# Moving the final turn-back and output quarters from after the pipeline into its last peeled turn, on two pairs of PSUM banks

A Trainium2 kernel in raw Bass, reviewed for correctness before it was run.

## The reference

~~~python
import numpy as np
import jax
import jax.numpy as jnp
def _softmax(x, axis=-1):
    return jax.nn.softmax(x, axis=axis)
def _gelu(x):
    return jax.nn.gelu(x, approximate=True)
def _silu(x):
    return jax.nn.silu(x)
def _sigmoid(x):
    return jax.nn.sigmoid(x)
def _layernorm(x, axis=-1, eps=1e-05):
    m = jnp.mean(x, axis=axis, keepdims=True)
    v = jnp.var(x, axis=axis, keepdims=True)
    return (x - m) / jnp.sqrt(v + eps)
def _scatter_add(tgt, idx, src, axis=0):
    return tgt.at[idx].add(src)
def _segment_sum(src, seg, n):
    return jax.ops.segment_sum(src, seg, n)
kernel_name = 'mk_flamingo_gated_d1_seqx_r8_b5b1f0'
def setup_inputs(seed: int=0):
    np.random.seed(seed)
    _w = jnp.asarray
    def _rec_inputs():
        import jax
        import jax.numpy as jnp
        _rk = jax.random.key(seed)
        x = -0.0003929 + 0.9999 * jax.random.normal(jax.random.fold_in(_rk, 1), (16, 128, 128), jnp.float32)
        _lenS = 128 - jax.random.randint(jax.random.fold_in(_rk, 7), (16,), 0, max(1, 128 // 4) + 1, jnp.int32)
        _lenS2 = 128 - jax.random.randint(jax.random.fold_in(_rk, 8), (16,), 0, max(1, 128 // 4) + 1, jnp.int32)
        _ctx_1024P = jax.random.normal(jax.random.fold_in(_rk, 11), (16, 16, 128), jnp.float32)
        _ctx_1024c = jax.random.dirichlet(jax.random.fold_in(_rk, 511), 0.3 * jnp.ones((16,), jnp.float32), (16, 128))
        _ctx_1024t = jnp.einsum('bsk,bkd->bsd', _ctx_1024c, _ctx_1024P)
        _ctx_1024t = _ctx_1024t * jax.lax.rsqrt(jnp.mean(jnp.square(_ctx_1024t)) + 1e-12) * 0.953939
        ctx_1024 = 2.81802e-05 + 1.00001 * (_ctx_1024t + 0.3 * jax.random.normal(jax.random.fold_in(_rk, 611), (16, 128, 128), jnp.float32))
        _g = jax.random.normal(jax.random.fold_in(_rk, 9001), (2, 1), jnp.float32)
        _g = jnp.sign(_g) * jnp.maximum(jnp.abs(_g), 1.0) + (_g == 0) * 1.0
        g_xattn = _g[0]
        g_ffn = _g[1]
        return (x, ctx_1024, g_xattn, g_ffn)
    x, ctx_1024, g_xattn, g_ffn = _rec_inputs()
    def _L0_xattn_setup():
        import jax, jax.numpy as jnp
        import numpy as np
        import math
        D_MODEL = 128
        NUM_HEADS = 16
        BATCH, SEQ = (4, 512)
        key = jax.random.key(seed)
        ks = jax.random.split(key, 7)
        s = 1.0 / math.sqrt(D_MODEL)
        return {'query': jax.random.normal(ks[0], (BATCH, SEQ, D_MODEL), jnp.float32), 'value': jax.random.normal(ks[1], (BATCH, SEQ, D_MODEL), jnp.float32), 'Wq': jax.random.normal(ks[2], (D_MODEL, D_MODEL), jnp.float32) * s, 'bq': jax.random.normal(ks[3], (D_MODEL,), jnp.float32) * s, 'qk_b': jnp.zeros((D_MODEL,), jnp.float32), 'Wv': jax.random.normal(ks[4], (D_MODEL, D_MODEL), jnp.float32) * s, 'bv': jax.random.normal(ks[5], (D_MODEL,), jnp.float32) * s}
    _L0_xattn_all = _L0_xattn_setup()
    _L0_xattn_in = {k: v for k, v in _L0_xattn_all.items() if k in ('Wq', 'bq', 'qk_b', 'Wv', 'bv')}
    del _L0_xattn_all
    def _L0_ffn_setup():
        import jax, jax.numpy as jnp
        import numpy as np
        DIM = 128
        DEPTH = 6
        HEADS = 16
        DIM_HEAD = 64
        WINDOW = 32
        INNER = HEADS * DIM_HEAD
        DIM_INNER = int(DIM * 4 * 2 / 3)
        QK_SCALE = 8.0
        def shift_tokens(t):
            a, s = jnp.split(t, 2, -1)
            s = jnp.pad(s, ((0, 0), (1, 0), (0, 0)))[:, :-1]
            return jnp.concatenate([a, s], -1)
        def l2norm(t):
            return t / jnp.maximum(jnp.linalg.norm(t, axis=-1, keepdims=True), 1e-12)
        def rotate_half(x):
            x1, x2 = jnp.split(x, 2, -1)
            return jnp.concatenate([-x2, x1], -1)
        def rotary_tables(n):
            half = jnp.arange(0, DIM_HEAD, 2, dtype=jnp.float32)
            inv_freq = 1.0 / 10000.0 ** (half / DIM_HEAD)
            t = jnp.arange(n, dtype=jnp.float32)
            freqs = t[:, None] * inv_freq[None, :]
            freqs = jnp.concatenate([freqs, freqs], -1)
            base_scale = (half + 0.4 * DIM_HEAD) / (1.4 * DIM_HEAD)
            power = (t - n // 2) / (WINDOW // 2)
            scale = base_scale[None, :] ** power[:, None]
            scale = jnp.concatenate([scale, scale], -1)
            return (freqs, scale)
        def local_attention(q, k, v):
            b, h, n, d = q.shape
            w = WINDOW
            nw = n // w
            bq = q.reshape(b, h, nw, w, d)
            bk = k.reshape(b, h, nw, w, d)
            bv = v.reshape(b, h, nw, w, d)
            def look(t):
                p = jnp.pad(t, ((0, 0), (0, 0), (1, 0), (0, 0), (0, 0)))
                return jnp.concatenate([p[:, :, :nw], p[:, :, 1:]], axis=3)
            bk2, bv2 = (look(bk), look(bv))
            seq = jnp.arange(n).reshape(nw, w)
            seq_p = jnp.pad(seq, ((1, 0), (0, 0)), constant_values=-1)
            jt = jnp.concatenate([seq_p[:nw], seq_p[1:]], axis=1)
            it = seq[:, :, None]
            jb = jt[:, None, :]
            mask = (it < jb) | (it > jb + w) | (jb == -1)
            sim = jnp.einsum('bhwie,bhwje->bhwij', bq, bk2) * QK_SCALE
            sim = jnp.where(mask, -jnp.finfo(sim.dtype).max, sim)
            attn = jax.nn.softmax(sim, -1)
            out = jnp.einsum('bhwij,bhwje->bhwie', attn, bv2)
            return out.reshape(b, h, n, d)
        def attn_layer(x, Wqkv, qs, ksc, Wo):
            b, n, _ = x.shape
            qkv = x @ Wqkv
            q, k, v = jnp.split(qkv, 3, -1)
            sh = lambda t: t.reshape(b, n, HEADS, DIM_HEAD).transpose(0, 2, 1, 3)
            q, k, v = (sh(q), sh(k), sh(v))
            q = l2norm(q) * qs
            k = l2norm(k) * ksc
            freqs, scale = rotary_tables(n)
            cos, sin = (jnp.cos(freqs), jnp.sin(freqs))
            q = q * cos * scale + rotate_half(q) * sin * scale
            inv = 1.0 / scale
            k = k * cos * inv + rotate_half(k) * sin * inv
            out = local_attention(q, k, v)
            out = out.transpose(0, 2, 1, 3).reshape(b, n, INNER)
            return out @ Wo
        def ffn_layer(x, g, bln, W1, b1, W2, b2):
            mu = x.mean(-1, keepdims=True)
            var = ((x - mu) ** 2).mean(-1, keepdims=True)
            xn = (x - mu) / jnp.sqrt(var + 1e-05) * g + bln
            hg = xn @ W1 + b1
            a, gate = jnp.split(hg, 2, -1)
            return a * jax.nn.gelu(gate, approximate=False) @ W2 + b2
        key = jax.random.key(seed)
        ks = jax.random.split(key, 8)
        B, N = (2, 256)
        init = lambda k, shape: jax.random.normal(k, shape, jnp.float32) * 0.02
        return {'x': jax.random.normal(ks[0], (B, N, DIM), jnp.float32), 'Wqkv': init(ks[1], (DEPTH, DIM, 3 * INNER)), 'q_scale': jnp.ones((DEPTH, DIM_HEAD), jnp.float32), 'k_scale': jnp.ones((DEPTH, DIM_HEAD), jnp.float32), 'Wo': init(ks[2], (DEPTH, INNER, DIM)), 'ln_g': jnp.ones((DEPTH, DIM), jnp.float32), 'ln_b': jnp.zeros((DEPTH, DIM), jnp.float32), 'W1': init(ks[3], (DEPTH, DIM, 2 * DIM_INNER)), 'b1': jnp.zeros((DEPTH, 2 * DIM_INNER), jnp.float32), 'W2': init(ks[4], (DEPTH, DIM_INNER, DIM)), 'b2': jnp.zeros((DEPTH, DIM), jnp.float32)}
    _L0_ffn_all = _L0_ffn_setup()
    _L0_ffn_in = {k: v for k, v in _L0_ffn_all.items() if k in ('Wqkv', 'q_scale', 'k_scale', 'Wo', 'ln_g', 'ln_b', 'W1', 'b1', 'W2', 'b2')}
    del _L0_ffn_all
    return {'x': x, 'ctx_1024': ctx_1024, 'g_xattn': g_xattn, 'g_ffn': g_ffn, 'L0_xattn_Wq': _L0_xattn_in['Wq'], 'L0_xattn_bq': _L0_xattn_in['bq'], 'L0_xattn_qk_b': _L0_xattn_in['qk_b'], 'L0_xattn_Wv': _L0_xattn_in['Wv'], 'L0_xattn_bv': _L0_xattn_in['bv'], 'L0_ffn_Wqkv': _L0_ffn_in['Wqkv'], 'L0_ffn_q_scale': _L0_ffn_in['q_scale'], 'L0_ffn_k_scale': _L0_ffn_in['k_scale'], 'L0_ffn_Wo': _L0_ffn_in['Wo'], 'L0_ffn_ln_g': _L0_ffn_in['ln_g'], 'L0_ffn_ln_b': _L0_ffn_in['ln_b'], 'L0_ffn_W1': _L0_ffn_in['W1'], 'L0_ffn_b1': _L0_ffn_in['b1'], 'L0_ffn_W2': _L0_ffn_in['W2'], 'L0_ffn_b2': _L0_ffn_in['b2']}
def reference(x, ctx_1024, g_xattn, g_ffn, L0_xattn_Wq, L0_xattn_bq, L0_xattn_qk_b, L0_xattn_Wv, L0_xattn_bv, L0_ffn_Wqkv, L0_ffn_q_scale, L0_ffn_k_scale, L0_ffn_Wo, L0_ffn_ln_g, L0_ffn_ln_b, L0_ffn_W1, L0_ffn_b1, L0_ffn_W2, L0_ffn_b2):
    import jax
    import jax.numpy as jnp
    def _L0_xattn_ref(query, value, Wq, bq, qk_b, Wv, bv):
        import jax, jax.numpy as jnp
        import numpy as np
        import math
        D_MODEL = 128
        NUM_HEADS = 16
        BATCH, SEQ = (4, 512)
        q = jnp.einsum('bsd,ed->bse', query, Wq) + bq + qk_b
        v = jnp.einsum('bsd,ed->bse', value, Wv) + bv
        inv_scale = math.sqrt(query.shape[-1] / NUM_HEADS)
        scores = jnp.einsum('bqd,bkd->bqk', q, v) / inv_scale
        attn = jax.nn.softmax(scores, axis=-1)
        return jnp.einsum('bqk,bkd->bqd', attn, v)
    def _L0_ffn_ref(x, Wqkv, q_scale, k_scale, Wo, ln_g, ln_b, W1, b1, W2, b2):
        import jax, jax.numpy as jnp
        import numpy as np
        DIM = 128
        DEPTH = 6
        HEADS = 16
        DIM_HEAD = 64
        WINDOW = 32
        INNER = HEADS * DIM_HEAD
        DIM_INNER = int(DIM * 4 * 2 / 3)
        QK_SCALE = 8.0
        def shift_tokens(t):
            a, s = jnp.split(t, 2, -1)
            s = jnp.pad(s, ((0, 0), (1, 0), (0, 0)))[:, :-1]
            return jnp.concatenate([a, s], -1)
        def l2norm(t):
            return t / jnp.maximum(jnp.linalg.norm(t, axis=-1, keepdims=True), 1e-12)
        def rotate_half(x):
            x1, x2 = jnp.split(x, 2, -1)
            return jnp.concatenate([-x2, x1], -1)
        def rotary_tables(n):
            half = jnp.arange(0, DIM_HEAD, 2, dtype=jnp.float32)
            inv_freq = 1.0 / 10000.0 ** (half / DIM_HEAD)
            t = jnp.arange(n, dtype=jnp.float32)
            freqs = t[:, None] * inv_freq[None, :]
            freqs = jnp.concatenate([freqs, freqs], -1)
            base_scale = (half + 0.4 * DIM_HEAD) / (1.4 * DIM_HEAD)
            power = (t - n // 2) / (WINDOW // 2)
            scale = base_scale[None, :] ** power[:, None]
            scale = jnp.concatenate([scale, scale], -1)
            return (freqs, scale)
        def local_attention(q, k, v):
            b, h, n, d = q.shape
            w = WINDOW
            nw = n // w
            bq = q.reshape(b, h, nw, w, d)
            bk = k.reshape(b, h, nw, w, d)
            bv = v.reshape(b, h, nw, w, d)
            def look(t):
                p = jnp.pad(t, ((0, 0), (0, 0), (1, 0), (0, 0), (0, 0)))
                return jnp.concatenate([p[:, :, :nw], p[:, :, 1:]], axis=3)
            bk2, bv2 = (look(bk), look(bv))
            seq = jnp.arange(n).reshape(nw, w)
            seq_p = jnp.pad(seq, ((1, 0), (0, 0)), constant_values=-1)
            jt = jnp.concatenate([seq_p[:nw], seq_p[1:]], axis=1)
            it = seq[:, :, None]
            jb = jt[:, None, :]
            mask = (it < jb) | (it > jb + w) | (jb == -1)
            sim = jnp.einsum('bhwie,bhwje->bhwij', bq, bk2) * QK_SCALE
            sim = jnp.where(mask, -jnp.finfo(sim.dtype).max, sim)
            attn = jax.nn.softmax(sim, -1)
            out = jnp.einsum('bhwij,bhwje->bhwie', attn, bv2)
            return out.reshape(b, h, n, d)
        def attn_layer(x, Wqkv, qs, ksc, Wo):
            b, n, _ = x.shape
            qkv = x @ Wqkv
            q, k, v = jnp.split(qkv, 3, -1)
            sh = lambda t: t.reshape(b, n, HEADS, DIM_HEAD).transpose(0, 2, 1, 3)
            q, k, v = (sh(q), sh(k), sh(v))
            q = l2norm(q) * qs
            k = l2norm(k) * ksc
            freqs, scale = rotary_tables(n)
            cos, sin = (jnp.cos(freqs), jnp.sin(freqs))
            q = q * cos * scale + rotate_half(q) * sin * scale
            inv = 1.0 / scale
            k = k * cos * inv + rotate_half(k) * sin * inv
            out = local_attention(q, k, v)
            out = out.transpose(0, 2, 1, 3).reshape(b, n, INNER)
            return out @ Wo
        def ffn_layer(x, g, bln, W1, b1, W2, b2):
            mu = x.mean(-1, keepdims=True)
            var = ((x - mu) ** 2).mean(-1, keepdims=True)
            xn = (x - mu) / jnp.sqrt(var + 1e-05) * g + bln
            hg = xn @ W1 + b1
            a, gate = jnp.split(hg, 2, -1)
            return a * jax.nn.gelu(gate, approximate=False) @ W2 + b2
        for i in range(DEPTH):
            x = attn_layer(shift_tokens(x), Wqkv[i], q_scale[i], k_scale[i], Wo[i]) + x
            x = ffn_layer(shift_tokens(x), ln_g[i], ln_b[i], W1[i], b1[i], W2[i], b2[i]) + x
        return x
    x = x + jnp.tanh(g_xattn[0]) * _L0_xattn_ref(_layernorm(x, axis=-1), ctx_1024, L0_xattn_Wq, L0_xattn_bq, L0_xattn_qk_b, L0_xattn_Wv, L0_xattn_bv)
    x = x + jnp.tanh(g_ffn[0]) * _L0_ffn_ref(_layernorm(x, axis=-1), L0_ffn_Wqkv, L0_ffn_q_scale, L0_ffn_k_scale, L0_ffn_Wo, L0_ffn_ln_g, L0_ffn_ln_b, L0_ffn_W1, L0_ffn_b1, L0_ffn_W2, L0_ffn_b2)
    return x
_drawn_inputs = setup_inputs
def setup_inputs(seed=0):
    import zlib
    import numpy as np
    out = dict(_drawn_inputs(seed))
    spreads = {'L0_xattn_qk_b': (0.0, 0.1),
     'L0_ffn_q_scale': (1.0, 0.2),
     'L0_ffn_k_scale': (1.0, 0.599),
     'L0_ffn_ln_g': (1.0, 0.6),
     'L0_ffn_ln_b': (0.0, 0.8),
     'L0_ffn_b1': (0.0, 0.1),
     'L0_ffn_b2': (0.0, 0.1)}
    factors = {}
    for name, (base, spread) in spreads.items():
        noise = np.random.default_rng([zlib.crc32(name.encode()), seed]).standard_normal(out[name].shape)
        drawn = base * np.exp(spread * noise) if base else spread * noise
        out[name] = jnp.asarray(drawn.astype(out[name].dtype))
    for name, factor in factors.items():
        out[name] = (out[name] * factor).astype(out[name].dtype)
    return out
~~~

## The kernel before

This version passed the check below.

Parts that the change does not touch are left out, as marked.

~~~python
import numpy as np
import concourse.bass as bass
from concourse import mybir
from contextlib import ExitStack
L, NB, S, D = 6, 16, 128, 128
N = L * NB
HEADS, DH, WINDOW = 16, 64, 32
INNER = HEADS * DH
DI = int(D * 4 * 2 / 3)
HC = 512 // DH
NCH = 2 * INNER // 512
CHUNK_AT = [0, INNER, 512, INNER + 512, 2 * INNER, 2 * INNER + 512]
QKV = 3 * INNER
BLOCK = -(-(QKV + 2 * DI) // (NB // 2))
W_SPLIT_SIZE = BLOCK * (NB // 2)
KT2 = -(-DI // 128)
DI_ROWS = [min(128, DI - 128 * t) for t in range(KT2)]
VALUE, GATE = 0, 1
UP_TILES = [[(GATE, 0), (GATE, 1)], [(GATE, 2), (VALUE, 2)], [(VALUE, 0), (VALUE, 1)]]
RAW_SLOTS = 4
PAIRS, LAYER_PAIRS = N // 2, NB // 2
LAST = 2
HIGH_LAG, LOW_LAG = 0, 1
START = 16
GB = 4
CROSS_HEADS = 16
NEG = -1e30
SS_SCALE_LOG2 = 20
def program(nc, x, ctxT, Wqkv, Wo, W1, W2, by_feature, every_token, shape_consts, out):
    F32, F32R, BF16 = mybir.dt.float32, mybir.dt.float32r, mybir.dt.bfloat16
    ALU, ACT, AX = mybir.AluOpType, mybir.ActivationFunctionType, mybir.AxisListType.X
    ds = bass.ds
    es = ExitStack()
    def sb(name, shape, dt=F32):
        return es.enter_context(nc.sbuf_tensor(name, shape, dt))
    def sem(name):
        return es.enter_context(nc.semaphore(name))
    with es:
        R = sb("R", [128, NB, S + 1])
# ... lines 40 to 47 left out
        TC = sb("TC", [128, L, 2, DH])
        TS = sb("TS", [128, L, 2, DH])
# ... lines 50 to 52 left out
        F_LNG = 2 * 128 + 3
# ... lines 54 to 77 left out
        P = sb("P", [128, 2, 2, 8, DH])
        PT = sb("PT", [128, 2, 2, 512])
        v = sb("v", [128, 2, INNER])
        vs = sb("vs", [128, 2, INNER])
        OT = sb("OT", [128, INNER // 128, 2, S])
# ... lines 83 to 89 left out
        H = OT[:].rearrange("p k r s -> p (k r) s")
# ... lines 91 to 106 left out
        def bank(name):
            return es.enter_context(nc.psum_tensor("bank_" + name, [128, 512], F32))
        K = [bank(str(k)) for k in range(8)]
        X_, V_, VT_, Q_ = K[0:2], K[2:4], K[4:6], K[6:8]
# ... lines 111 to 114 left out
        SP_SEMS = [vs_full, wo_loaded, w2_loaded, w1_loaded]
# ... lines 116 to 118 left out
        PE_SEMS = (ch_full + v_full + qkT_full + sc_full + PT_full + up_full + [pv_full, Wo_full, xc_full, var_full, y_full])
# ... lines 120 to 123 left out
        DVE_SEMS = (rot_done + ss_done + t2_done + mx_done + sc_out + sum_done + rs_done
# ... lines 125 to 130 left out
        ACT_SEMS = (sq_done + v_ready + q_ready + k_ready + exp_done + PT_ready + OT_ready
# ... lines 132 to 134 left out
        POOL_SEMS = add_done + qk_ready + P_ready + [ss_ready, W_split, xs_split]
# ... lines 136 to 141 left out
        c_sc, c_mx, c_nm, c_exp, c_rc, c_rg, c_pT, c_pTs, c_o, c_x1, c_hn, c_hT = (
            sem(s) for s in ("c_sc", "c_mx", "c_nm", "c_exp", "c_rc", "c_rg", "c_pT", "c_pTs", "c_o", "c_x1", "c_hn", "c_hT"))
        fin_ready, fin_turned = sem("fin_ready"), sem("fin_turned")
        wait_met = sem("wait_met")
        def n_(n):
            return n + START
        def pipeline(eng, step, split_lag=0):
            def peeled(it):
                step(it, lambda lag: 0 <= it - lag < PAIRS, split_lag <= it < split_lag + PAIRS - LAYER_PAIRS)
            first, rest = LAST + 1, split_lag + PAIRS - LAYER_PAIRS
            for it in range(first):
                peeled(it)
            with eng.Fori(0, rest - first) as k:
                step(k + first, lambda lag: True, True)
            with eng.Fori(0, PAIRS - rest) as k:
                step(k + rest, lambda lag: True, False)
            for it in range(PAIRS, PAIRS + LAST):
                peeled(it)
        OF_PAIR = ("Wo", "xc", "up", "down")
        FREED = {"chunk": lambda k: [sq_done[k], rot_done[k], t2_done[k]],
                 "v": lambda k: [v_ready[k]],
                 "turn_qk": lambda k: [k_ready[k // 2] if k % 2 else q_ready[k // 2]],
                 "scores": lambda k: [sc_out[k]],
                 "turn_p": lambda k: [PT_ready[k]],
                 "values": lambda k: [OT_ready[k]],
                 "Wo": lambda k: [res_done],
                 "xc": lambda k: [xf_ready],
                 "up": lambda k: [[gelu_done], [hh_ready], [hh_ready]][k],
                 "down": lambda k: [h_ready]}
        BANK_USERS = [
            [("chunk", 1, 0, 0), ("up", 0, 0, 2), ("v", 1, 0, 0), ("chunk", 1, 1, 0)],
            [("turn_qk", 3, 1, 1), ("turn_qk", 2, 1, 1), ("scores", 1, 1, 1), ("values", 1, 0, 1), ("turn_qk", 2, 0, 0), ("turn_qk", 3, 0, 0)],
            [("chunk", 0, 0, 0), ("turn_p", 0, 0, 1), ("chunk", 2, 0, 0), ("chunk", 3, 1, 0), ("turn_qk", 0, 0, 0), ("v", 0, 1, 0)],
            [("v", 0, 0, 0), ("turn_p", 0, 1, 1), ("values", 0, 1, 1), ("xc", 0, 0, 1)],
            [("turn_qk", 0, 1, 1), ("up", 1, 0, 2), ("down", 0, 0, 2), ("chunk", 0, 1, 0), ("v", 1, 1, 0)],
            [("up", 2, 0, 2), ("turn_p", 1, 1, 1), ("values", 1, 1, 1), ("Wo", 0, 0, 1), ("scores", 0, 0, 0)],
            [("turn_qk", 1, 1, 1), ("turn_p", 1, 0, 1), ("values", 0, 0, 1), ("chunk", 2, 1, 0)],
            [("scores", 0, 1, 1), ("chunk", 3, 0, 0), ("turn_qk", 1, 0, 0), ("scores", 1, 0, 0)]]
        SQUARE_TURNS = [(3, 1, 1), (2, 1, 1), (0, 1, 1), (1, 1, 1), (1, 0, 0), (0, 0, 0), (2, 0, 0), (3, 0, 0)]
        SINE_BACK = [[1, 1], [1, 0], [0, 0], [0, 1]]
        QUERIES_BACK = [[1, 0], [1, 0]]
        KEYS_BACK = [[1, 0], [1, 0]]
# ... lines 184 to 197 left out
        def bank_left(it, kind, k=0, r=0):
# ... lines 199 to 207 left out
            return []
        def column(at, pair, per=1, k=0, rows=slice(0, 128)):
            return fc[rows, ds(pair // LAYER_PAIRS * per + (at + k), 1)]
        def layer(pair):
# ... lines 212 to 229 left out
        N_INPUTS = 5
# ... lines 231 to 234 left out
        PAIR = 2 * GB
# ... lines 236 to 239 left out
        def _(sp):
# ... lines 241 to 261 left out
            def load_out(l):
                if l >= 1:
                    sp.wait_ge(Wo_full, n_(LAYER_PAIRS * l))
                sp.dma_start(WoS[:], Wo[l].rearrange("(k p) n -> p k n", p=128)).then_inc(wo_loaded, 16)
            def load_down(l):
                if l >= 1:
                    sp.wait_ge(y_full, n_(LAYER_PAIRS * l))
                sp.dma_start(W2S[:, 0:KT2 - 1], W2[l, 0:(KT2 - 1) * 128].rearrange("(k p) n -> p k n", p=128)
                             ).then_inc(w2_loaded, 16)
                sp.dma_start(W2S[0:DI_ROWS[-1], KT2 - 1], W2[l, (KT2 - 1) * 128:DI]).then_inc(w2_loaded, 16)
            def place_up(l):
                sp.wait_ge(W_split, (l + 1) * (NB // 2) + START)
                if l >= 1:
                    sp.wait_ge(xf_read, n_(LAYER_PAIRS * l))
                at = l % 2 * W_SPLIT_SIZE + QKV
                for dst, src in ((W1h, Wh), (W1l, Wl)):
# ... lines 278 to 304 left out
            for q in range(4):
                sp.wait_ge(fin_ready, q + 1)
                sp.dma_start(out[4 * q:4 * q + 4].rearrange("b s d -> s b d"),
                             X1[:, 4 * q:4 * q + 4]).then_inc(out_done, 16)
            sp.wait_ge(out_done, 64)
        @block.gpsimd
        def _(pool):
            for s in POOL_SEMS:
                pool.sem_inc(s, START)
            def lower_part(k, block):
                pool.wait_ge(high_ready, k + 1 + START)
                pool.sem_inc(wait_met, 1)
                nc.gpsimd.tensor_tensor(part_block(Wl, k, block), raw_block(block), part_block(Wh, k, block),
                                        ALU.subtract).then_inc(W_split, 1)
            def step(it, on, splitting):
                def x_rest(lag):
                    pair = it - lag
                    pool.wait_ge(xsh_ready, n_(pair) + 1)
                    pool.sem_inc(wait_met, 1)
                    nc.gpsimd.tensor_tensor(xsl[:], shifted_pair(pair), xsh[:], ALU.subtract).then_inc(xs_split, 1)
                def add(c, lag, r):
                    n = (it - lag) * 2 + r
                    pool.wait_ge(rot_done[c], n_(n) + 1)
                    pool.wait_ge(t2_done[c], n_(n) + 1)
                    nc.gpsimd.tensor_tensor(u[:, r, c], u[:, r, c], t2[:, r, c % 2], ALU.add).then_inc(add_done[c], 1)
                def bound_norms(lag, r):
                    n = (it - lag) * 2 + r
                    for c in range(NCH):
                        pool.wait_ge(ss_done[c], n_(n) + 1)
                    pool.wait_ge(ln_done, n_(n) - 1)
                    pool.sem_inc(wait_met, 1)
                    nc.gpsimd.tensor_scalar_max(ssc[:, r], ss[:, r], 1e-24).then_inc(ss_ready, 1)
                def normalise(c, lag, r):
# ... lines 338 to 340 left out
                    nc.gpsimd.tensor_tensor(by_head(u[:, r, c]), by_head(u[:, r, c]),
                                            spread(rn[:, r, HC * c:HC * c + HC], HC, DH), ALU.mult).then_inc(qk_ready[c], 1)
                def divide(e, lag, r):
                    n = (it - lag) * 2 + r
                    pool.wait_ge(rs_done[e], n_(n) + 1)
                    nc.gpsimd.tensor_tensor(P[:, r, e], P[:, r, e], spread(rs[:, r, e], 8, DH),
                                            ALU.mult).then_inc(P_ready[e], 1)
                def split_low():
                    pair = it - LOW_LAG
# ... lines 350 to 402 left out
        def _(act):
# ... lines 404 to 422 left out
            with act.Fori(0, NB // PAIR) as pair:
# ... lines 424 to 446 left out
                for j in range(2):
                    act.wait_ge(c_hT, pair * 2 + j + 1 + START)
                    act.sem_inc(wait_met, 1)
                    for g in range(2):
                        p = slice(64 * g, 64 * g + 64)
                        i = nc.scalar.copy(R[p, ds(pair * PAIR + GB * j, GB), g:g + S],
                                           X_[j][p].rearrange("p (b s) -> p b s", b=GB))
                    i.then_inc(h_ready, GB // 2)
            def step(it, on, splitting):
                def x_parts(lag):
                    pair = it - lag
                    act.wait_ge(h_ready, n_(pair) + 1)
                    act.wait_ge(x_read[0], n_(pair * 2) - 1)
                    act.wait_ge(x_read[1], n_(pair * 2))
                    act.sem_inc(wait_met, 1)
                    nc.scalar.copy(xsh[:], shifted_pair(pair)).then_inc(xsh_ready, 1)
                def square(c, lag, r):
# ... lines 464 to 468 left out
                def norms(lag, r):
# ... lines 470 to 474 left out
                    for c in range(NCH):
                        act.wait_ge(qk_ready[c], n_(n) - 1)
                    act.sem_inc(wait_met, 1)
                    nc.scalar.activation(rn[:, r], lnv[:, r], ACT.Exp, scale=-0.5, bias=exp_col).then_inc(rn_ready, 1)
                def queries(s, lag, r):
# ... lines 480 to 516 left out
                def inverse_deviation(lag):
                    pair = it - lag
                    act.wait_ge(var_full, n_(pair) + 1)
                    act.wait_ge(rstd_ready, n_(pair))
                    act.sem_inc(wait_met, 1)
                    nc.scalar.activation(lvx[:], bank_of("xc")[:, 2 * S:4 * S], ACT.Ln, bias=eps_col).then_inc(lv_done, 1)
                    act.wait_ge(lv_done, n_(pair) + 1)
                    act.wait_ge(xng_done, n_(pair))
                    nc.scalar.activation(rstdx[:], lvx[:], ACT.Exp, scale=-0.5).then_inc(rstd_ready, 1)
                def upper_x(lag):
                    pair = it - lag
                    act.wait_ge(xng_done, n_(pair) + 1)
                    act.wait_ge(xf_read, n_(pair))
                    act.sem_inc(wait_met, 1)
                    nc.scalar.activation(xfh[:], normal_bank(), ACT.Identity, bias=column(F_LNB, pair)).then_inc(xfh_done, 1)
                def gelu(lag):
# ... lines 533 to 536 left out
                    act.wait_ge(hh_ready, n_(pair))
                    act.sem_inc(wait_met, 1)
                    for t, w in enumerate(DI_ROWS):
                        i = nc.scalar.activation(gate[0:w, t], up_out(GATE, t), ACT.Gelu,
# ... lines 541 to 543 left out
                def split_high():
# ... lines 545 to 548 left out
                    act.wait_ge(x_read[1], n_(pair * 2))
                    act.wait_ge(w1_loaded, pair // LAYER_PAIRS * 32 + START)
                    upper_part(pair + LAYER_PAIRS, pair % LAYER_PAIRS)
                if on(1):
# ... lines 553 to 612 left out
        def _(dve):
# ... lines 614 to 617 left out
            nc.vector.memset(vs[0:32], 0.0)
            nc.vector.memset(R[64:128, :, 0:1], 0.0).then_inc(consts_done, 1)
            dve.wait_ge(in_ready, 16 * N_INPUTS)
            nc.vector.tensor_tensor(bqs[:], bqc[:, 0:1], bqc[:, 1:2], ALU.add).then_inc(bqs_ready, 1)
            def cross_norm(pair, s, src, dst, done):
                first = pair * 4 + 2 * s + START
# ... lines 624 to 627 left out
                for j in range(2):
                    dve.wait_ge(c_st, first + j + 1)
                    dve.sem_inc(wait_met, 1)
                    for t in range(GB):
                        i = nc.vector.bn_aggr(mv4[:, j, t], st4[:, j, t])
# ... lines 633 to 640 left out
            with dve.Fori(0, NB // PAIR) as pair:
# ... lines 642 to 646 left out
                dve.wait_ge(c_hT, pair * 2 + START)
                dve.sem_inc(wait_met, 1)
                cross_norm(pair, 0, lambda j: rows(H, j), lambda j: tiles(xh4[j]), (c_xh, 1))
                for j in range(2):
                    dve.wait_ge(c_v, pair * 2 + j + 1 + START)
                    nc.vector.tensor_tensor(by_batch(v4[j]), by_batch(V_[j][:]),
                                            bvb[:].unsqueeze(1).broadcast_to([128, GB, D]), ALU.add).then_inc(c_vs, 1)
                for j in range(2):
                    dve.wait_ge(c_sc, pair * 2 + j + 1 + START)
                    nc.vector.tensor_reduce(mx4[:, j], by_batch(X_[j][:]), AX, ALU.max).then_inc(c_mx, 1)
                    dve.wait_ge(c_mx, pair * 2 + j + 1 + START)
                    nc.vector.tensor_scalar_mul(nm4[:, j], mx4[:, j], -(D / CROSS_HEADS) ** -0.5).then_inc(c_nm, 1)
                dve.wait_ge(tanh_done, 1)
                for j in range(2):
                    dve.wait_ge(c_exp, pair * 2 + j + 1 + START)
                    nc.vector.reciprocal(rc4[:, j], sum4[:, j]).then_inc(c_rc, 1)
                    dve.wait_ge(c_rc, pair * 2 + j + 1 + START)
                    nc.vector.tensor_scalar_mul(rg4[:, j], rc4[:, j], tg[:, 0:1]).then_inc(c_rg, 1)
                for j in range(2):
                    dve.wait_ge(c_rg, pair * 2 + j + 1 + START)
                    dve.wait_ge(c_o, pair * 2 + j + 1 + START)
                    for t in range(GB):
                        i = nc.vector.scalar_tensor_tensor(out=rows(X1, j)[t], in0=tiles(VT_[j])[t], scalar=rg4[:, j, t:t + 1],
                                                           in1=rows(H, j)[t], op0=ALU.mult, op1=ALU.add)
                    i.then_inc(c_x1, 1)
                dve.wait_ge(c_x1, pair * 2 + 2 + START)
                dve.sem_inc(wait_met, 1)
                cross_norm(pair, 1, lambda j: rows(X1, j), lambda j: tiles(xh4[j]), (c_hn, 1))
            dve.wait_ge(tables_ready, 4)
            def step(it, on, splitting):
                def squares(c, lag, r):
                    n = (it - lag) * 2 + r
                    dve.wait_ge(sq_done[c], n_(n) + 1)
                    dve.wait_ge(ss_ready, n_(n) - 1)
                    nc.vector.tensor_reduce(ss[:, r, HC * c:HC * c + HC], by_head(square_out(c, r)), AX,
                                            ALU.add).then_inc(ss_done[c], 1)
                def straight(c, lag, r):
                    n = (it - lag) * 2 + r
                    dve.wait_ge(sq_done[c], n_(n) + 1)
                    dve.wait_ge(qkT_full[c], n_(n) - 1)
                    nc.vector.tensor_tensor(by_head(u[:, r, c]), by_head(bank_of("chunk", c, r)[:]),
                                            TC[:, layer(it - lag), c % 2].broadcast_to([128, HC, DH]),
                                            ALU.mult).then_inc(rot_done[c], 1)
                def swapped(c, lag, r):
                    n = (it - lag) * 2 + r
                    dve.wait_ge(sq_done[c], n_(n) + 1)
                    dve.wait_ge(add_done[(c + 2) % 4], n_(n - 2 * SINE_BACK[c][r]) + 1)
                    dve.sem_inc(wait_met, 1)
                    nc.vector.tensor_tensor(halves(t2[:, r, c % 2]), halves(bank_of("chunk", c, r)[:])[:, :, ::-1, :],
                                            TS[:, layer(it - lag), c % 2].broadcast_to([128, HC, DH]).rearrange(
                                                "p h (a d) -> p h a d", a=2), ALU.mult).then_inc(t2_done[c], 1)
                def maxima(e, lag, r):
                    n = (it - lag) * 2 + r
# ... lines 700 to 709 left out
                def row_sums(e, lag, r):
                    n = (it - lag) * 2 + r
                    dve.wait_ge(exp_done[e], n_(n) + 1)
                    dve.wait_ge(P_ready[e], n_(n) - 1)
                    nc.vector.tensor_reduce(psum[:, r, e], P[:, r, e], AX, ALU.add).then_inc(sum_done[e], 1)
                    dve.wait_ge(sum_done[e], n_(n) + 1)
                    nc.vector.reciprocal(rs[:, r, e], psum[:, r, e]).then_inc(rs_done[e], 1)
                def residual(lag):
                    pair = it - lag
                    dve.wait_ge(Wo_full, n_(pair) + 1)
                    dve.sem_inc(wait_met, 1)
                    for g, x_ in enumerate(halves_of_pair(pair)):
                        i = nc.vector.tensor_tensor(x_, two(bank_of("Wo")[64 * g:64 * g + 64, 0:2 * S]), x_, ALU.add)
                    i.then_inc(res_done, 1)
                def normal(lag):
                    pair = it - lag
                    dve.wait_ge(rstd_ready, n_(pair) + 1)
                    dve.wait_ge(xfh_done, n_(pair))
                    dve.sem_inc(wait_met, 1)
                    nc.vector.scalar_tensor_tensor(out=normal_bank(), in0=normal_bank(), scalar=column(F_LNG, pair),
                                                   in1=rstdx[:], op0=ALU.mult, op1=ALU.mult).then_inc(xng_done, 1)
                def lower_x(lag):
                    pair = it - lag
                    dve.wait_ge(xfh_done, n_(pair) + 1)
                    dve.wait_ge(xng_done, n_(pair) + 1)
                    dve.sem_inc(wait_met, 1)
                    nc.vector.scalar_tensor_tensor(out=xfl[:], in0=normal_bank(), scalar=column(F_LNB, pair), in1=xfh[:],
                                                   op0=ALU.add, op1=ALU.subtract).then_inc(xf_ready, 1)
                def gated(lag):
                    pair = it - lag
                    dve.wait_ge(gelu_done, n_(pair) + 1)
                    dve.wait_ge(up_full[2], n_(pair) + 1)
                    dve.wait_ge(y_full, n_(pair))
                    dve.sem_inc(wait_met, 1)
                    for t, w in enumerate(DI_ROWS):
                        i = nc.vector.scalar_tensor_tensor(
# ... lines 746 to 749 left out
                def feed_back(lag):
                    pair = it - lag
                    dve.wait_ge(y_full, n_(pair) + 1)
                    dve.sem_inc(wait_met, 1)
                    for g, x_ in enumerate(halves_of_pair(pair)):
                        p = slice(64 * g, 64 * g + 64)
                        i = nc.vector.scalar_tensor_tensor(out=x_, in0=two(bank_of("down")[p, 0:2 * S]),
                                                           scalar=column(F_B2, pair, rows=p), in1=x_, op0=ALU.add,
                                                           op1=ALU.add)
                    i.then_inc(h_ready, 1)
                if on(2):
                    residual(2)
                if on(1):
                    straight(2, 1, 1)
                    swapped(1, 1, 1)
                    swapped(2, 1, 1)
                if on(2):
                    normal(2)
                if on(1):
                    maxima(1, 1, 0)
                    maxima(0, 1, 0)
                if on(2):
                    lower_x(2)
                if on(1):
                    minus_maxima(1, 1, 0)
                    minus_maxima(0, 1, 0)
                if on(0):
                    straight(1, 0, 0)
                    swapped(1, 0, 0)
                if on(1):
                    row_sums(1, 1, 0)
                    row_sums(0, 1, 0)
                if on(0):
                    swapped(0, 0, 0)
                    straight(0, 0, 0)
                if on(1):
                    maxima(0, 1, 1)
                    minus_maxima(0, 1, 1)
                    maxima(1, 1, 1)
                    minus_maxima(1, 1, 1)
                if on(0):
                    squares(1, 0, 0)
                if on(2):
                    gated(2)
                if on(1):
                    row_sums(1, 1, 1)
                    row_sums(0, 1, 1)
                if on(0):
                    squares(0, 0, 0)
                    straight(2, 0, 0)
                    swapped(2, 0, 0)
                    squares(2, 0, 0)
                    squares(3, 0, 0)
                if on(2):
                    feed_back(2)
                if on(0):
                    straight(3, 0, 0)
                    swapped(3, 0, 0)
                    squares(3, 0, 1)
                    squares(2, 0, 1)
                    swapped(3, 0, 1)
                    straight(3, 0, 1)
                    swapped(0, 0, 1)
                    squares(0, 0, 1)
                    straight(0, 0, 1)
                    squares(1, 0, 1)
                    straight(1, 0, 1)
            def finish_quarter(q):
                dve.wait_ge(fin_turned, q + 1)
                for g in range(2):
                    x1 = X1[:, 4 * q:4 * q + 4, 64 * g:64 * g + 64]
                    i = nc.vector.scalar_tensor_tensor(out=x1, in0=K[2 * q + g][:, 0:256].rearrange("p (b d) -> p b d", b=4),
                                                       scalar=tg[:, 1:2], in1=x1, op0=ALU.mult, op1=ALU.add)
                i.then_inc(fin_ready, 1)
            pipeline(dve, step)
            for q in range(4):
                finish_quarter(q)
        @block.tensor
        def _(pe):
            for s in PE_SEMS + [c_xT, c_qv, c_v, c_sc, c_pT, c_o, c_hT]:
                pe.sem_inc(s, START)
            pe.wait_ge(in_ready, 16 * N_INPUTS)
            with pe.Fori(0, NB // PAIR) as pair:
                pe.wait_ge(h_ready, pair * (PAIR // 2) + START)
                for j in range(2):
                    pe.wait_ge(c_xh, pair * 2 + j + 1 + START)
                    for dst, src in zip(tiles(X_[j]), tiles(xh4[j])):
                        i = nc.tensor.transpose(dst, src, ident[:])
                    i.then_inc(c_xT, 1)
                for j in range(2):
                    pe.wait_ge(c_ctx, pair * 2 + j + 1 + START)
                    nc.tensor.matmul(VT_[j][:], wvT[:], cT[j], start=True, stop=True)
                    for dst, src in zip(tiles(V_[j]), tiles(cT[j])):
                        i = nc.tensor.matmul(dst, src, wvT[:], start=True, stop=True)
                    i.then_inc(c_v, 1)
                    pe.wait_ge(c_xTs, pair * 2 + j + 1 + START)
                    nc.tensor.matmul(Q_[j][:], wqT[:], xhT4[j], start=True, stop=True).then_inc(c_qv, 1)
                for j in range(2):
                    pe.wait_ge(c_qvs, pair * 2 + j + 1 + START)
# ... lines 849 to 851 left out
                for j in range(2):
                    pe.wait_ge(c_exp, pair * 2 + j + 1 + START)
                    pe.wait_ge(c_vs, pair * 2 + j + 1 + START)
                    for dst, src in zip(tiles(V_[j]), tiles(p4[j])):
                        i = nc.tensor.transpose(dst, src, ident[:])
                    i.then_inc(c_pT, 1)
                for j in range(2):
                    pe.wait_ge(c_pTs, pair * 2 + j + 1 + START)
                    for dst, p, w in zip(tiles(VT_[j]), tiles(pT4[j]), tiles(v4[j])):
                        i = nc.tensor.matmul(dst, p, w, start=True, stop=True)
                    i.then_inc(c_o, 1)
                for j in range(2):
                    pe.wait_ge(c_hn, pair * 2 + j + 1 + START)
                    for dst, src in zip(tiles(X_[j]), tiles(xh4[j])):
                        i = nc.tensor.transpose(dst, src, ident[:])
                    i.then_inc(c_hT, 1)
            pe.wait_ge(h_ready, n_(LAYER_PAIRS))
            pe.wait_ge(consts_act, 2)
            def step(it, on, splitting):
                def freed(kind, k=0, r=0):
                    for readers, value in bank_left(it, kind, k, r):
                        pe.wait_ge(readers, value)
                def product(out, x, w_at, pair, done):
                    w = ds(pair // LAYER_PAIRS % 2 * W_SPLIT_SIZE + w_at, 512)
                    nc.tensor.matmul(out, x[0], Wl[:, w], start=True, stop=False)
                    nc.tensor.matmul(out, x[1], Wh[:, w], start=False, stop=False)
                    nc.tensor.matmul(out, x[0], Wh[:, w], start=False, stop=True).then_inc(done, 1)
                def turn(bank, src, done):
                    for t in range(4):
                        i = nc.tensor.transpose(bank[:, 128 * t:128 * t + 128], src[:, 128 * t:128 * t + 128], ident[:])
                    i.then_inc(done, 1)
                def chunk(c, lag, r):
                    n = (it - lag) * 2 + r
                    pe.wait_ge(W_split, (it - lag) // LAYER_PAIRS * LAYER_PAIRS + LAYER_PAIRS + START)
                    pe.wait_ge(xs_split, n_(it - lag) + 1)
                    freed("chunk", c, r)
                    product(bank_of("chunk", c, r)[:], (xsh[:, r], xsl[:, r]), CHUNK_AT[c], it - lag, ch_full[c])
                def v_chunk(j, lag, r):
                    n = (it - lag) * 2 + r
                    pe.wait_ge(W_split, (it - lag) // LAYER_PAIRS * LAYER_PAIRS + LAYER_PAIRS + START)
                    pe.wait_ge(xs_split, n_(it - lag) + 1)
                    freed("v", j, r)
# ... lines 894 to 904 left out
                def scores(s, lag, r):
                    n = (it - lag) * 2 + r
                    pe.wait_ge(q_ready[s], n_(n) + 1)
                    pe.wait_ge(k_ready[s], n_(n) + 1)
                    pe.sem_inc(wait_met, 1)
                    for t2_ in range(2):
                        for h in range(2):
# ... lines 912 to 929 left out
                def values(lag, r):
# ... lines 931 to 935 left out
                    freed("values", 1, r)
                    pe.sem_inc(wait_met, 1)
                    for t in range(INNER // 128):
                        for w2 in range(2):
# ... lines 940 to 947 left out
                def project_out(lag):
                    pair = it - lag
                    pe.wait_ge(wo_loaded, pair // LAYER_PAIRS * 16 + 16 + START)
                    pe.wait_ge(OT_ready[0], n_(pair * 2) + 2)
                    pe.wait_ge(OT_ready[1], n_(pair * 2) + 2)
# ... lines 953 to 957 left out
                def centre(lag):
# ... lines 959 to 961 left out
                    nc.tensor.matmul(two(bank_of("xc")[:, 0:2 * S]), centring[:], shifted_pair(pair), start=True,
                                     stop=True).then_inc(xc_full, 1)
                def variance(lag):
                    pair = it - lag
                    pe.wait_ge(lsq_done, n_(pair) + 1)
                    nc.tensor.matmul(bank_of("xc")[:, 2 * S:4 * S], mean_of[:], sqx[:], start=True,
                                     stop=True).then_inc(var_full, 1)
                def up(j, lag):
                    pair = it - lag
                    pe.wait_ge(xf_ready, n_(pair) + 1)
                    pe.wait_ge(w1_loaded, pair // LAYER_PAIRS * 32 + 32 + START)
                    freed("up", j)
                    for kind, t in UP_TILES[j]:
                        w = slice(DI * kind + 128 * t, DI * kind + 128 * t + DI_ROWS[t])
                        nc.tensor.matmul(up_out(kind, t), W1l[:, w], xfh[:], start=True, stop=False)
                        nc.tensor.matmul(up_out(kind, t), W1h[:, w], xfl[:], start=False, stop=False)
                        i = nc.tensor.matmul(up_out(kind, t), W1h[:, w], xfh[:], start=False, stop=True)
                    i.then_inc(up_full[j], 1)
                def down(lag):
                    pair = it - lag
                    pe.wait_ge(hh_ready, n_(pair) + 1)
                    pe.wait_ge(w2_loaded, pair // LAYER_PAIRS * 32 + 32 + START)
                    freed("down")
                    for t, w in enumerate(DI_ROWS):
                        i = nc.tensor.matmul(bank_of("down")[:, 0:2 * S], W2S[0:w, t], hT[0:w, t], start=(t == 0),
                                             stop=(t == KT2 - 1))
                    i.then_inc(y_full, 1)
                if on(1):
                    scores(0, 1, 0)
                    scores(1, 1, 0)
                    turn_qk(3, 1, 1)
                    turn_qk(0, 1, 1)
                if on(0):
                    chunk(1, 0, 0)
                    chunk(0, 0, 0)
                if on(2):
                    up(1, 2)
                if on(0):
                    v_chunk(0, 0, 0)
                if on(1):
                    turn_qk(2, 1, 1)
                    masks(0, 1, 1)
                    turn_qk(1, 1, 1)
                if on(2):
                    up(0, 2)
                if on(1):
                    masks(1, 1, 1)
                    scores(1, 1, 1)
                    scores(0, 1, 1)
                if on(2):
                    up(2, 2)
                if on(1):
                    turn_p(0, 1, 0)
                if on(0):
                    v_chunk(1, 0, 0)
                if on(1):
                    turn_p(1, 1, 0)
                if on(0):
                    chunk(3, 0, 0)
                    chunk(2, 0, 0)
                if on(1):
                    values(1, 0)
                if on(2):
                    down(2)
                if on(1):
                    turn_p(1, 1, 1)
                if on(0):
                    chunk(1, 0, 1)
                if on(1):
                    turn_p(0, 1, 1)
# ... lines 1032 to 1038 left out
                    turn_qk(2, 0, 0)
                    turn_qk(1, 0, 0)
                if on(1):
                    project_out(1)
                if on(0):
                    turn_qk(0, 0, 0)
                    masks(1, 0, 0)
                    turn_qk(3, 0, 0)
                    v_chunk(1, 0, 1)
                if on(1):
                    centre(1)
                if on(0):
                    v_chunk(0, 0, 1)
                if on(1):
                    variance(1)
                if on(0):
                    masks(0, 0, 0)
            pipeline(pe, step)
            pe.wait_ge(h_ready, n_(PAIRS + LAYER_PAIRS))
            pe.sem_inc(wait_met, 1)
            for q in range(4):
                for b in range(4):
                    for g in range(2):
                        p = slice(64 * g, 64 * g + 64)
                        i = nc.tensor.matmul(K[2 * q + g][:, 64 * b:64 * b + 64], R[p, 4 * q + b, g:g + S],
                                             ident[p, 64 * g:64 * g + 64], start=True, stop=True)
                i.then_inc(fin_turned, 1)
def rotary_constants():
    f = np.float32
    half = np.arange(0, DH, 2, dtype=f)
    inv_freq = (f(1.0) / f(10000.0) ** (half / f(DH))).astype(f)
    t = np.arange(S, dtype=f)
    freqs = t[:, None] * inv_freq[None, :]
    base = ((half + f(0.4 * DH)) / f(1.4 * DH)).astype(f)
    power = ((t - S // 2) / f(WINDOW // 2)).astype(f)
    scale = (base[None, :] ** power[:, None]).astype(f)
    cos, sin = np.cos(freqs), np.sin(freqs)
    q = np.stack([np.concatenate([cos * scale * f(8)] * 2, -1), np.concatenate([cos / scale] * 2, -1)], 1)
    s = np.stack([np.concatenate([-sin * scale * f(8), sin * scale * f(8)], -1),
                  np.concatenate([-sin / scale, sin / scale], -1)], 1)
    return q.astype(f), s.astype(f)
def band_mask():
    i, c = np.arange(WINDOW)[:, None], np.arange(2 * WINDOW)[None, :]
    band = np.where((c < i) | (c > i + WINDOW), NEG, 0.0).astype(np.float32)
    first = np.where(c < WINDOW, np.float32(NEG), band)
    rows = [[first if (w2, wh) == (0, 0) else band for wh in range(2)] for w2 in range(2) for e in range(2)]
    return np.concatenate([np.concatenate(r, 1) for r in rows], 0)
_INS = ['x', 'ctx_1024', 'L0_ffn_Wqkv', 'L0_ffn_Wo', 'L0_ffn_W1', 'L0_ffn_W2']
def kernel(**inputs):
# ... lines 1088 to 1106 left out
    for name in _INS + list(gathered):
# ... lines 1108 to 1112 left out
        args.append(nc.dram_tensor(f"in_{name}_dram", a.shape, mybir.dt.from_np(a.dtype), kind="ExternalInput").ap())
    out = nc.dram_tensor("out_dram", (NB, S, D), mybir.dt.float32, kind="ExternalOutput").ap()
# ... lines 1115 to 1117 left out
~~~

## The change

Before the change, PE turned the whole residual back to row layout after the pipeline had drained, using all eight PSUM banks. DVE then formed four output quarters in a serial tail. The change does quarters 0, 1 and 2 inside the last peeled turn, where only pair 47 is still in its feed-forward stage and the batches of those quarters are already final. Two pairs of banks alternate through `FINAL_BANKS`, `fin_ready` guards their reuse, and only quarter 3 remains after the pipeline, so the output DMAs start earlier.

~~~diff
--- before.py
+++ after.py
@@ -156,8 +156,11 @@
             with eng.Fori(0, PAIRS - rest) as k:
                 step(k + rest, lambda lag: True, False)
             for it in range(PAIRS, PAIRS + LAST):
                 peeled(it)
+        def last_turn(it):
+            return isinstance(it, int) and it == PAIRS + LAST - 1
+        FINAL_BANKS = [[K[0], K[2]], [K[6], K[7]]]
         OF_PAIR = ("Wo", "xc", "up", "down")
         FREED = {"chunk": lambda k: [sq_done[k], rot_done[k], t2_done[k]],
                  "v": lambda k: [v_ready[k]],
                  "turn_qk": lambda k: [k_ready[k // 2] if k % 2 else q_ready[k // 2]],
@@ -672,8 +675,15 @@
                 dve.wait_ge(c_x1, pair * 2 + 2 + START)
                 dve.sem_inc(wait_met, 1)
                 cross_norm(pair, 1, lambda j: rows(X1, j), lambda j: tiles(xh4[j]), (c_hn, 1))
             dve.wait_ge(tables_ready, 4)
+            def finish_quarter(q):
+                dve.wait_ge(fin_turned, q + 1)
+                for g in range(2):
+                    x1 = X1[:, 4 * q:4 * q + 4, 64 * g:64 * g + 64]
+                    i = nc.vector.scalar_tensor_tensor(out=x1, in0=FINAL_BANKS[q % 2][g][:, 0:256].rearrange("p (b d) -> p b d", b=4),
+                                                       scalar=tg[:, 1:2], in1=x1, op0=ALU.mult, op1=ALU.add)
+                i.then_inc(fin_ready, 1)
             def step(it, on, splitting):
                 def squares(c, lag, r):
                     n = (it - lag) * 2 + r
                     dve.wait_ge(sq_done[c], n_(n) + 1)
@@ -769,8 +779,11 @@
                     maxima(1, 1, 0)
                     maxima(0, 1, 0)
                 if on(2):
                     lower_x(2)
+                if last_turn(it):
+                    finish_quarter(0)
+                    finish_quarter(1)
                 if on(1):
                     minus_maxima(1, 1, 0)
                     minus_maxima(0, 1, 0)
                 if on(0):
@@ -790,8 +803,10 @@
                 if on(0):
                     squares(1, 0, 0)
                 if on(2):
                     gated(2)
+                if last_turn(it):
+                    finish_quarter(2)
                 if on(1):
                     row_sums(1, 1, 1)
                     row_sums(0, 1, 1)
                 if on(0):
@@ -813,18 +828,10 @@
                     squares(0, 0, 1)
                     straight(0, 0, 1)
                     squares(1, 0, 1)
                     straight(1, 0, 1)
-            def finish_quarter(q):
-                dve.wait_ge(fin_turned, q + 1)
-                for g in range(2):
-                    x1 = X1[:, 4 * q:4 * q + 4, 64 * g:64 * g + 64]
-                    i = nc.vector.scalar_tensor_tensor(out=x1, in0=K[2 * q + g][:, 0:256].rearrange("p (b d) -> p b d", b=4),
-                                                       scalar=tg[:, 1:2], in1=x1, op0=ALU.mult, op1=ALU.add)
-                i.then_inc(fin_ready, 1)
             pipeline(dve, step)
-            for q in range(4):
-                finish_quarter(q)
+            finish_quarter(3)
         @block.tensor
         def _(pe):
             for s in PE_SEMS + [c_xT, c_qv, c_v, c_sc, c_pT, c_o, c_hT]:
                 pe.sem_inc(s, START)
@@ -866,8 +873,19 @@
                         i = nc.tensor.transpose(dst, src, ident[:])
                     i.then_inc(c_hT, 1)
             pe.wait_ge(h_ready, n_(LAYER_PAIRS))
             pe.wait_ge(consts_act, 2)
+            def turn_back(q):
+                pe.wait_ge(h_ready, n_(PAIRS + 2 * q + 2))
+                if q >= 2:
+                    pe.wait_ge(fin_ready, q - 1)
+                pe.sem_inc(wait_met, 1)
+                for b in range(4):
+                    for g in range(2):
+                        p = slice(64 * g, 64 * g + 64)
+                        i = nc.tensor.matmul(FINAL_BANKS[q % 2][g][:, 64 * b:64 * b + 64], R[p, 4 * q + b, g:g + S],
+                                             ident[p, 64 * g:64 * g + 64], start=True, stop=True)
+                i.then_inc(fin_turned, 1)
             def step(it, on, splitting):
                 def freed(kind, k=0, r=0):
                     for readers, value in bank_left(it, kind, k, r):
                         pe.wait_ge(readers, value)
@@ -985,8 +1003,11 @@
                     for t, w in enumerate(DI_ROWS):
                         i = nc.tensor.matmul(bank_of("down")[:, 0:2 * S], W2S[0:w, t], hT[0:w, t], start=(t == 0),
                                              stop=(t == KT2 - 1))
                     i.then_inc(y_full, 1)
+                if last_turn(it):
+                    turn_back(0)
+                    turn_back(1)
                 if on(1):
                     scores(0, 1, 0)
                     scores(1, 1, 0)
                     turn_qk(3, 1, 1)
@@ -1009,8 +1030,10 @@
                     scores(1, 1, 1)
                     scores(0, 1, 1)
                 if on(2):
                     up(2, 2)
+                if last_turn(it):
+                    turn_back(2)
                 if on(1):
                     turn_p(0, 1, 0)
                 if on(0):
                     v_chunk(1, 0, 0)
@@ -1053,17 +1076,9 @@
                     variance(1)
                 if on(0):
                     masks(0, 0, 0)
             pipeline(pe, step)
-            pe.wait_ge(h_ready, n_(PAIRS + LAYER_PAIRS))
-            pe.sem_inc(wait_met, 1)
-            for q in range(4):
-                for b in range(4):
-                    for g in range(2):
-                        p = slice(64 * g, 64 * g + 64)
-                        i = nc.tensor.matmul(K[2 * q + g][:, 64 * b:64 * b + 64], R[p, 4 * q + b, g:g + S],
-                                             ident[p, 64 * g:64 * g + 64], start=True, stop=True)
-                i.then_inc(fin_turned, 1)
+            turn_back(3)
 def rotary_constants():
     f = np.float32
     half = np.arange(0, DH, 2, dtype=f)
     inv_freq = (f(1.0) / f(10000.0) ** (half / f(DH))).astype(f)
~~~

## The check

The check is the build for the chip, then a run in the instruction-level simulator with its race detector on. The run must end, and the outputs must be finite and agree with the reference within bounds. The ways it can end:

A. it passes
B. a data race: two accesses to the same memory (SBUF, PSUM or DRAM) that nothing orders, a PSUM bank conflict among them
C. a semaphore race: a wait that different increments can meet, or an increment or clear that is not ordered with a wait and can change what the wait sees
D. deadlock or hang: instructions wait on each other for ever, whether the build finds the cycle, the simulator stops, or the run times out
E. NaN or inf turns up in an output or on the way
F. wrong values: finite, but they differ from the reference by more than the check allows
G. a read of memory that was never written or still holds another tile's data, or an access out of bounds
H. the build refuses the kernel: no space, an operand or instruction that the hardware rules do not allow, or a check of the builder such as low-precision accumulation
I. the chip stops the program with an error

## The review, before the run

**Which turn.** PAIRS = 48 and LAST = 2, so `last_turn` is true only for the peeled `it` = 49. The `Fori` trips pass an expression, so the `isinstance` test rejects them. At 49 only `on(2)` holds, for pair 47. PE issues turn_back(0), turn_back(1), up(1), up(0), up(2), turn_back(2), down, turn_back(3). DVE issues residual, normal, lower_x, finish(0), finish(1), gated, finish(2), feed_back, finish(3).

**h_ready.** The cross stage adds 2 x 2 x 2 = 8 and each `feed_back` adds 1. Quarter q needs pairs up to 41+2q, which gives START+8+42+2q. That equals `n_(PAIRS + 2 * q + 2)`. For q = 3 this is n_(56), the old wait. Safe.

**fin_turned and fin_ready.** Each gets one increment per quarter, in order, from one engine, and neither is offset by START. `pe.wait_ge(fin_ready, q - 1)` waits for 1 at q = 2 and 2 at q = 3, so finish(0) or finish(1) has read the pair before it is rewritten. SP's waits still match. Safe.

**Deadlock.** turn_back(0) and (1) wait only on old `h_ready` values. finish(2) follows `gated`, whose `up_full[2]` PE raises before turn_back(2). turn_back(3) waits for pair 47's `feed_back`, which precedes finish(3). There is no cycle.

**R, X1 and shapes.** In the last turn R is written only for batches 14 and 15, which turn_back(0..2) do not read. X1 quarters are disjoint. The slices and arithmetic are as before.

**Banks on entry.** Pair 46's gelu read of K[0] is covered by PE's `hh_ready` wait in its `down`. The last values, turn_p and scores users of K[2], K[6] and K[7] at turn 48 should be covered by the waits PE must make for PT, P and `OT_ready` before `project_out`. Some of those lines are not shown.

**Banks during the last turn.** This is the least trusted place. Reading `BANK_USERS` as K[0] to K[7] in order, the lag-2 users are `("up", 0, 0, 2)` in the first list, `("up", 1, 0, 2)` and `("down", 0, 0, 2)` in the fifth, and `("up", 2, 0, 2)` in the sixth. The `xc` bank, K[3], is still live for normal, upper_x and lower_x. The idle banks are therefore K[1], K[2], K[6] and K[7]. `FINAL_BANKS = [[K[0], K[2]], [K[6], K[7]]]` takes K[0], which pair 47's up(0) also uses.

1. turn_back(0) writes K[0][:, 0:256] and finish(0) reads it on DVE. PE's up(0) then writes K[0] with `start=True`. Its waits are `xf_ready`, `w1_loaded` and `freed("up", 0)`. `xf_ready` comes from lower_x, which DVE issues before finish(0). `freed` knows only `BANK_USERS`, which the change does not extend. Nothing makes up(0) wait for `fin_ready` 1, so this write is unordered with DVE's read.

2. turn_back(2) writes K[0][:, 0:256] right after up(2). Its waits are old `h_ready` values and `fin_ready` >= 1. ACT's gelu for pair 47 reads gate tiles 0 and 1 from that bank after `up_full[0]`. PE does not learn of `gelu_done` until `down` waits on `hh_ready`, and `down` comes after turn_back(2). This write is unordered with ACT's read, and a late gelu would take turned residual for gate values.

In time, finish(0) probably reads K[0] while up(1) is still running, so the first overlap may not change values. No semaphore enforces that, and a race detector needs only the missing order. The Trainium skill's PSUM page also says that a TensorE write and another engine's read in one bank and quadrant collide even at different columns. In K[0], PE program order protects only PE's own writes.

**Numerics.** Unchanged if the banks held. No uninitialised read: every finish waits on its turn.

The remaining doubt is the hidden `bank_of` mapping. Had the lists been permuted over K, the conflict could vanish.

Chances: A 6%, B 87%, C 1%, D 1%, E 0.5%, F 3%, G 0.5%, H 0.5%, I 0.5%.

Forecast: B.

## The result

The version failed with a data race.

~~~text
PsumBankConflict: PSUM bank conflict (core 0): PE WRITE(bank_0) and the earlier DVE READ(bank_0) both use PSUM bank 0, partitions 0-31, and nothing orders them: the earlier instruction is DVE instruction #2485 and engine PE is only synchronized with DVE instructions through #2484. Two engines may not access one 2048-byte PSUM bank within the same 32-partition quadrant at the same time, reads included and whether or not their bytes overlap (here partitions 0-127 on DVE and 0-127 on PE): the bank is one single-ported RAM per partition and the hardware does not arbitrate. On trn2 the NEFF runs to completion and NRT reports TRAINIUM_NC_ERROR_TYPE_PSUM_COLLISION (NRT_EXEC_COMPLETED_WITH_ERR, code 1004), a colliding read can return corrupted data and a colliding Activation or DVE write is mostly dropped; measured for every pairing of a PE write, an Activation read or write and a DVE read or write in one block, clean across quadrants and across banks. Order the two with a semaphore wait, or put them on different banks. (neuron-cc's scheduler fences such pairs, in a pass concourse does not run; Tile serializes the accesses to each PSUM bank.)
Prior Instruction I-3626 : DVE TensorScalarPtr wait:S[fin_turned]>=1 out=[dt.float32@X1_set:[[2048, 128], [128, 4], [1, 64]]] in=[dt.float32@bank_0_set:[[512, 128], [1, 256]], dt.float32@tg_set+1:[[2, 128], [1, 1]], dt.float32@X1_set:[[2048, 128], [128, 4], [1, 64]]] op0=AluOpType.mult reverse0=False op1=AluOpType.add reverse1=False apply_transpose=False is_tensor_scalar_addr=False is_scalar_tensor_tensor=True is_tensor_tensor_scan=False negate_second_output=False 
Current Instruction I-6435 :  PE Matmult wait:S[gelu_done]>=63 out=[dt.float32@bank_0_set:[[512, 128], [1, 256]]] in=[dt.float32r@xfh_set:[[256, 128], [1, 256]], dt.float32r@W1l_set+341:[[682, 128], [1, 128]]] start_tensor_calc=True stop_tensor_calc=False tile_size=(128, 128) tile_position=(0, 0) 
~~~

## The repair

A later version passed the same check. Against the failing version:

~~~diff
--- before.py
+++ after.py
@@ -153,19 +153,19 @@
                 peeled(it)
             with eng.Fori(0, rest - first) as k:
                 step(k + first, lambda lag: True, True)
             with eng.Fori(0, PAIRS - rest) as k:
                 step(k + rest, lambda lag: True, False)
             for it in range(PAIRS, PAIRS + LAST):
                 peeled(it)
         def last_turn(it):
             return isinstance(it, int) and it == PAIRS + LAST - 1
-        FINAL_BANKS = [[K[0], K[2]], [K[6], K[7]]]
+        FINAL_BANKS = [[K[1], K[2]], [K[6], K[7]]]
         OF_PAIR = ("Wo", "xc", "up", "down")
         FREED = {"chunk": lambda k: [sq_done[k], rot_done[k], t2_done[k]],
                  "v": lambda k: [v_ready[k]],
                  "turn_qk": lambda k: [k_ready[k // 2] if k % 2 else q_ready[k // 2]],
                  "scores": lambda k: [sc_out[k]],
                  "turn_p": lambda k: [PT_ready[k]],
                  "values": lambda k: [OT_ready[k]],
                  "Wo": lambda k: [res_done],
                  "xc": lambda k: [xf_ready],
~~~

## Why

**The fault.** `FINAL_BANKS = [[K[0], K[2]], [K[6], K[7]]]` gives quarter 0 a bank that the last peeled turn still uses. The first list of `BANK_USERS` holds `("up", 0, 0, 2)`, so `up(0, 2)` of the last pair writes K[0].

**The count.** PAIRS = 48 and LAST = 2, so `last_turn` is true at `it` = 49, and lag 2 is pair 47. The PE wait in the message, `gelu_done>=63`, is START + 47 = `n_(47)`. It asks that gelu of pairs 0 to 46 is done, so the instruction belongs to pair 47. Its operand `W1l_set+341` is DI * GATE + 128 * 0 with DI = 341, and `start_tensor_calc=True` marks an opening product. It is the first matmul of `up(0, 2)`.

**The order of events.**
- PE runs `turn_back(0)`, which fills `K[0][:, 0:256]` and raises `fin_turned` to 1.
- DVE runs `lower_x(2)`, which raises `xf_ready`, and then `finish_quarter(0)`. Its g = 0 instruction is the "Prior Instruction": it waits for `fin_turned` >= 1 and reads `bank_0`, 256 columns.
- PE runs `up(1, 2)`, which waits for `xf_ready`, and then `up(0, 2)`, which writes the same 256 columns of `bank_0`.

What PE knows of DVE at that point comes from `xf_ready`, and `lower_x` stands directly before `finish_quarter(0)` in DVE's order. That fits the message: synchronized "through #2484", while the reader is #2485. `freed("up", 0)` yields the wait on `gelu_done`, the reader of the earlier `up` tile. The final turns are not in `BANK_USERS`. The new `fin_ready` waits stand only in `turn_back` for q >= 2, so they order a later turn-back behind the read of its pair of banks, and not the `up` that comes between.

**A second gap on the same bank.** `turn_back(2)` writes K[0] straight after `up(2, 2)`. ACT's `gelu` of pair 47 reads the gate tiles there, and PE learns of it only at `down`. The check reported only the first conflict, so no run shows this one.

**The repair.** It changes one entry, K[0] to K[1]. The second list of `BANK_USERS` has only lags 0 and 1, the readers of those users (`queries`, `keys`, `maxima`, `minus_maxima`, `o_out(1, 1, 0)`) run at lag 1, and neither lag is on at `it` = 49, so nothing else uses K[1] in that turn. This removes the reported pair and, by the code, the `turn_back(2)` against `gelu` pair as well. It is a cure: the last turn's `up` and `gelu` now use a different bank from the final turns and need no order with them. On entry, one earlier user of K[1], `("values", 1, 0, 1)`, is covered by `project_out`, which waits for `OT_ready[1]` at turn 48. The orders of the others rest partly on lines left out, and the passing run covers them.

The moved `finish_quarter` and `turn_back` calls, the `h_ready` thresholds and the `fin_ready` waits are unchanged by the repair and were not at fault.

**Not settled.** The message shows a missing order, not that the read and the write overlapped in time in the simulated run.

## On a chip

It could do harm: the Trainium skill's PSUM page says that a TensorE write and a VectorE read in one bank and quadrant at once are not arbitrated, raise `PSUM_COLLISION` (status 1004) and mostly corrupt the read. By the code, a `finish_quarter(0)` that ran late would also read gate products in place of the turned residual, since both use columns 0 to 255. If the read always finished first nothing of this pair would show, and no chip run is printed.

## The review in hindsight

The review was right, and its first numbered overlap is the pair the tool printed. The deciding step was: "`xf_ready` comes from lower_x, which DVE issues before finish(0). `freed` knows only `BANK_USERS`, which the change does not extend." Listing the lag-2 users bank by bank first, and then asking which wait of `up(0)` covers the new reader, found the fault without a run. It also named K[1] among the idle banks, which is the one the repair takes.

Its stated doubt was whether `BANK_USERS` follows K in order, since `bank_of` is left out. The message closes it for K[0] by placing the `up` matmul on `bank_0`.

The message adds one thing: `[:, 0:256]` and the gate tile 0 output are the same columns, so a late read would have taken wrong data too. The second overlap, with `gelu`, stands on the code alone.

## What to carry to other kernels

When work is moved from after a drained pipeline into its last turn, list every bank that turn still uses, stage by stage, and take scratch banks from the rest or order the shared ones with waits. A table that produces the waits, such as `BANK_USERS`, does not cover users added outside it. For each new reader, find the wait by which the bank's next writer learns of it: a semaphore raised one instruction earlier on the reader's engine does not cover the read. Choosing a bank that is idle in that turn removes the need for waits against that turn's other users; readers from earlier turns must still be ordered before the first scratch write, and each reuse of the scratch bank must still be ordered after the read before it.
